# A change to a kernel

A Trainium2 kernel in raw Bass. Each change is traced through the code before it is run; then its result is given, and at the end why.

## The inputs

The reference program's inputs, by name, type and shape:

~~~text
r_x: float32 [1024, 2048]
ids: int32 [1024, 4]
tbl_0: float32 [1000000, 4]
tbl_1: float32 [10000, 4]
tbl_2: float32 [10000, 4]
tbl_3: float32 [100000, 4]
W_top1: float32 [2560, 512]
b_top1: float32 [512]
W_top2: float32 [512, 256]
b_top2: float32 [256]
W_top3: float32 [256, 1]
L0_rec_er_W1: float32 [2048, 2048]
L0_rec_er_b1: float32 [2048]
L0_rec_er_g1: float32 [2048]
L0_rec_er_be1: float32 [2048]
L0_rec_er_W2: float32 [2048, 2048]
L0_rec_er_b2: float32 [2048]
L0_rec_ei_W1: float32 [2048, 2048]
L0_rec_ei_b1: float32 [2048]
L0_rec_ei_g1: float32 [2048]
L0_rec_ei_be1: float32 [2048]
L0_rec_ei_W2: float32 [2048, 2048]
L0_rec_ei_b2: float32 [2048]
L0_rec_Wq_r: float32 [512, 512]
L0_rec_bq_r: float32 [512]
L0_rec_Wq_i: float32 [512, 512]
L0_rec_bq_i: float32 [512]
L0_rec_Wk_r: float32 [512, 512]
L0_rec_bk_r: float32 [512]
L0_rec_Wk_i: float32 [512, 512]
L0_rec_bk_i: float32 [512]
L0_rec_Wv_r: float32 [512, 512]
L0_rec_bv_r: float32 [512]
L0_rec_Wv_i: float32 [512, 512]
L0_rec_bv_i: float32 [512]
L0_rec_Wo_r: float32 [512, 512]
L0_rec_bo_r: float32 [512]
L0_rec_Wo_i: float32 [512, 512]
L0_rec_bo_i: float32 [512]
L0_rec_int_Wr: float32 [4, 512, 512]
L0_rec_int_Wi: float32 [4, 512, 512]
L0_rec_meas_Mr: float32 [512, 512]
L0_rec_meas_Mi: float32 [512, 512]
L0_rec_post_W: float32 [512, 512]
L0_rec_post_b: float32 [512]
L0_rec_post_g: float32 [512]
L0_rec_post_be: float32 [512]
~~~

## The kernel

This version passes the check below. Parts that the changes do not touch are left out, as marked.

~~~python
from contextlib import ExitStack
import concourse.bass as bass
import concourse.mybir as mybir
F32 = mybir.dt.float32
F32R = mybir.dt.float32r
BF16 = mybir.dt.bfloat16
U32 = mybir.dt.uint32
ACT = mybir.ActivationFunctionType
ALU = mybir.AluOpType
AX = mybir.AxisListType
P = 128
TOK = 1024
IN, HID, D, N, OUT = 2048, 2048, 512, 4, 512
# ... lines 14 to 18 left out
W = 512
TT = TOK // P
# ... lines 21 to 24 left out
CHUNKS_A = 2 * HID // W + 1
# ... lines 26 to 30 left out
COL_PG = COL_BC + 8 * KD
COL_PBE = COL_PG + KD
# ... lines 33 to 78 left out
def phase_first_layers(nc, g):
    s = Stage(nc, "a")
    XRAW = 4
    with s.ctx:
# ... lines 83 to 88 left out
        bias = s.sb("bias", [P, CHUNKS_A * W])
# ... lines 90 to 105 left out
        def _(sp):
            sp.dma_start(bias[:, :], g.row1.rearrange("c n -> (c n)").partition_broadcast(P)).then_inc(bias_in, 16)
# ... lines 108 to 138 left out
        def _(dve):
# ... lines 140 to 143 left out
            def evacuate(c):
                for t in range(TT):
# ... lines 146 to 148 left out
                    dve.tensor_tensor(hst[:, t, :], g.ps[:, t, :], bias[:, bass.ts(c, W)],
                                      ALU.add).then_inc(bank_read, 1)
# ... lines 151 to 192 left out
def phase_second_layers(nc, g):
# ... lines 194 to 197 left out
    with s.ctx:
# ... lines 199 to 238 left out
        def _(pool):
# ... lines 240 to 247 left out
            for br in range(2):
# ... lines 249 to 253 left out
                with pool.Fori(0, KD) as k:
                    for pair in range(2):
                        for half in range(2):
                            for h, t, done, sent in ((0, shi, s_hi, st_hi), (1, slo, s_split, st_lo)):
                                pool.wait_ge(done, br * (4 * CH) + k * 8 + (4 * pair + 2 * half + 2 + 4 * h))
                                dst = g.s_scr.rearrange(
                                        "e h c p k n b -> p e h c k (n b)")[
                                    :, br:br + 1, h, half * (W // GB):(half + 1) * (W // GB), bass.ds(k, 1),
                                    2 * pair * GB:2 * pair * GB + 2 * GB]
# ... lines 263 to 269 left out
        def _(act):
# ... lines 271 to 275 left out
            def s_high(br, c):
                for b in range(4):
# ... lines 278 to 281 left out
                    act.activation(shi[:, b // 2, :, b % 2, :], acc[b].rearrange("p (g b) -> p g b", b=GB), ACT.Identity,
                                   bias=b2[:, b % 2:b % 2 + 1]).then_inc(s_hi, 1)
# ... lines 284 to 287 left out
            act.activation(rstd[:, :], mv[:, :, 1], ACT.Sqrt, bias=g.eps_ln[:, :]).then_inc(std_done, 1)
            for br in range(2):
                for j in range(ST):
                    w_high(br * CH, j)
                    for k in (2 * j, 2 * j + 1):
# ... lines 293 to 296 left out
                        act.activation(gf[:, k % 2, :], g.ps[:, 2 * (k % 2):2 * (k % 2) + 2, :].rearrange("p a n -> p (a n)"),
                                       ACT.Gelu, bias=gain_shift(br, 1, k),
                                       scale=gain_shift(br, 0, k)).then_inc(gelu_done, 1)
# ... lines 300 to 314 left out
        def _(dve):
# ... lines 316 to 322 left out
            def s_low(br, c):
                chunk_bias(br * CH + c)
                dve.wait_ge(b2_ready, br * CH + (c + 1))
                for b in range(4):
# ... lines 327 to 329 left out
                    dve.scalar_tensor_tensor(out=slo[:, b // 2, :, b % 2, :],
                                             in0=acc[b].rearrange("p (g b) -> p g b", b=GB),
                                             scalar=b2[:, b % 2:b % 2 + 1],
                                             in1=shi[:, b // 2, :, b % 2, :].bitcast(F32), op0=ALU.add,
# ... lines 334 to 425 left out
def phase_attention(nc, g):
# ... lines 427 to 430 left out
    GH = NG * 2
    NP = 8 * KD
    TR = 6
    M_Q, M_K, M_V, M_O = 0, 2, 4, 6
    with s.ctx:
# ... lines 436 to 447 left out
        mag = s.sb("mag", [P, KD, GH, N])
# ... lines 449 to 468 left out
        summed = s.sem("summed")
        masked = s.sem("masked")
        picked = s.sem("picked")
        mag_done = s.sem("mag_done")
# ... lines 473 to 552 left out
        def _(act):
            def q_evac(b, m):
# ... lines 555 to 557 left out
                for e in range(2):
                    for h in range(2):
                        ins = act.activation(qs[half(e), m % 2, h, :], b_q[half(h), e * C:(e + 1) * C], ACT.Identity,
                                             bias=bcol(M_Q + e, m, half(h)))
                    ins.then_inc(q_read, 1)
            def square(b, m):
                for h in range(2):
                    act.wait_ge(scored, b * 8 + (2 * m + h + 1))
                    if not isinstance(b, int) or 4 * b + m >= 1:
                        act.wait_ge(summed, b * 4 + m)
                    act.activation(sq[:, h, :], b_sc[:, h, :], ACT.Square).then_inc(squared, 1)
# ... lines 569 to 573 left out
            def o_high(b, m):
# ... lines 575 to 577 left out
                for e in range(2):
                    for h in range(2):
                        x = COL_BVH + 2 * m + h
                        ins = act.activation(ohi[half(h), m, e, :], b_pm[half(e), h * C:(h + 1) * C], ACT.Identity,
                                             bias=g.cols[half(e), x:x + 1])
# ... lines 583 to 589 left out
            def magnitude(b):
# ... lines 591 to 593 left out
                act.activation(mag[:, :, :, :], mg2[:, :, :, :], ACT.Sqrt, scale=1.0 / HD,
                               bias=g.tiny_hd[:, :]).then_inc(mag_done, 1)
# ... lines 596 to 600 left out
            def a_high(b, m):
                act.wait_ge(wo_full, b * 4 + (m + 1))
                act.wait_ge(stored[m % 2], b * 128 + 64 * (m // 2 + 1))
                for e in range(2):
                    act.activation(by_state(ahi[:, m % 2, e, :]), by_group(b_vo[:, m % 2, e * C:(e + 1) * C]), ACT.Identity,
                                   bias=bcol(M_O + e, m)).then_inc(a_hi, 1)
# ... lines 607 to 643 left out
        def _(dve):
            def k_evac(b, m):
# ... lines 646 to 648 left out
                for h in range(2):
                    for e, part, at_half, sign in K_PARTS:
                        ins = dve.tensor_scalar(ks[half(at_half), m % 2, h, part, :], b_k[half(h), m % 2, e * C:(e + 1) * C],
                                                bcol(M_K + e, m, half(h)), float(sign), ALU.add, ALU.mult)
                    ins.then_inc(k_read[h], 1)
            def pick(b, m):
# ... lines 655 to 658 left out
                dve.tensor_tensor(m2[:, :].rearrange("p (h c) -> p h c", h=2), sqv[:, 0], sqv[:, 1], ALU.add).then_inc(summed, 1)
                sqv = m2[:, :].rearrange("p (g c) -> p g c", g=GH)
                mask = g.mask[:, :, :].rearrange("p n b -> p (n b)").unsqueeze(1).to_broadcast([P, GH, P])
                dve.wait_ge(summed, b * 4 + (m + 1))
                dve.tensor_tensor(sqv, sqv, mask, ALU.mult).then_inc(masked, 1)
                dve.wait_ge(masked, b * 4 + (m + 1))
                if not isinstance(b, int) or b >= 1:
                    dve.wait_ge(mag_done, b)
                dve.tensor_reduce(mg2[:, m, :, :].rearrange("p g n -> p (g n)"),
                                  m2[:, :].rearrange("p (x b) -> p x b", b=GB), AX.X, ALU.add).then_inc(picked, 1)
            def shift(b):
                dve.wait_ge(mag_done, b + 1)
                if not isinstance(b, int) or b >= 1:
                    dve.wait_ge(dif_done, b)
                dve.tensor_reduce(top[:, :, :].rearrange("p k g -> p (k g)"),
                                  mag[:, :, :, :].rearrange("p k g n -> p (k g) n"), AX.X, ALU.max).then_inc(top_done, 1)
                dve.wait_ge(top_done, b + 1)
                dve.tensor_tensor(dif[:, :, :, :].rearrange("p k g n -> p (k g) n"),
                                  mag[:, :, :, :].rearrange("p k g n -> p (k g) n"),
                                  top[:, :, :].rearrange("p k g -> p (k g)").unsqueeze(2).to_broadcast([P, KD * GH, N]),
                                  ALU.subtract).then_inc(dif_done, 1)
            def total(b):
                dve.wait_ge(exp_done, b + 1)
                dve.tensor_reduce(tot[:, :, :].rearrange("p k g -> p (k g)"),
                                  ex[:, :, :, :].rearrange("p k g n -> p (k g) n"), AX.X, ALU.add).then_inc(tot_done, 1)
# ... lines 684 to 697 left out
            def o_low(b, m):
                dve.wait_ge(o_hi, b * 8 + (2 * m + 2))
                for e in range(2):
                    for h in range(2):
                        ins = dve.scalar_tensor_tensor(
                            out=olo[half(h), m, e, :], in0=b_pm[half(e), h * C:(h + 1) * C],
                            scalar=bcol(M_V + e, m, half(h)), in1=ohi[half(h), m, e, :].bitcast(F32),
                            op0=ALU.add, op1=ALU.subtract)
                    ins.then_inc(o_split, 1)
            def a_low(b, m):
                dve.wait_ge(stored[m % 2], b * 128 + 64 * (m // 2 + 1))
                dve.wait_ge(a_hi, b * 8 + (2 * m + 2))
                for e in range(2):
                    for gr in range(NG):
                        ins = dve.scalar_tensor_tensor(
                            out=by_state(alo[:, m % 2, e, :])[:, gr], in0=by_group(b_vo[:, m % 2, e * C:(e + 1) * C])[:, gr],
                            scalar=bcol(M_O + e, m), in1=by_state(ahi[:, m % 2, e, :].bitcast(F32))[:, gr],
                            op0=ALU.add, op1=ALU.subtract)
# ... lines 716 to 863 left out
def phase_finish(nc, g):
# ... lines 865 to 868 left out
    LEAST = 1e-34
    FLOOR = 2e-38
    HELPED = [(0, 1)]
    WEIGHED = {(0, 1): 0, (0, 2): 1, (0, 3): 1, (1, 2): 2, (1, 3): 2, (2, 3): 2}
    TAKES = sum(WEIGHED[p] for p in HELPED)
    STEPS = 2 + 1 + 6 + 2 * (6 - len(HELPED)) + 3 + sum(WEIGHED.values()) - TAKES
    W_MR, W_MI, W_POST, W_T1, W_T2 = 0, KD, 2 * KD, 3 * KD, 4 * KD
    with s.ctx:
# ... lines 877 to 884 left out
        sqi = s.sb("sqi", [P, 2, W])
        mag = s.sb("mag", [P, N, W])
        inv = s.sb("inv", [P, N, W])
        cs = s.sb("cs", [P, 2, N, W])
        zero = s.sb("zero", [P, N, W], BF16)
# ... lines 890 to 897 left out
        k01 = s.sb("k01", [P, 2])
# ... lines 899 to 912 left out
        z = sqi[:, 0, :]
        yt, yj = sqi[:, 1, 0:TOP2], sqi[:, 1, TOP2:]
# ... lines 915 to 921 left out
        emb_in = s.sem("emb_in")
        k_made = s.sem("k_made")
        a_loaded = [s.sem(f"a_loaded{i}") for i in range(2)]
        negated = s.sem("negated")
        multiplied = s.sem("multiplied")
        squared = s.sem("squared")
        summed = s.sem("summed")
        mag_done = s.sem("mag_done")
        seeded = s.sem("seeded")
# ... lines 931 to 978 left out
        def zeroth(t):
            return isinstance(t, int) and t == 0
        def done_units(t, n):
            return t * N + (N + n + 1)
        def p_of(i, j):
            return pc[:, 0, :] if (i, j) in HELPED else tt[:, 0, :]
        @block.sync
        def _(sp):
            def load(t, n):
                if not zeroth(t) or n >= 2:
                    sp.wait_ge(multiplied, t * 8 + (2 * n - 2))
                for half in range(P // BT):
                    src = g.a_scr[bass.ds(t * (P // BT) + half, 1), n].rearrange("o p v k t -> p (o v k) t")
                    sp.dma_start(ax[:, n % 2, :, :, half * BT:(half + 1) * BT].bitcast(F32).rearrange(
                        "p v k t -> p (v k) t"), src).then_inc(a_loaded[n % 2], 16)
            def piece(i):
                if i >= TR:
                    sp.wait_ge(w_split, i - TR + 1)
                sp.dma_start(wraw[:, i % NP, :], g.w_pieces[PC_INT + i]).then_inc(w_loaded[i % TR], 16)
            def store(t):
                sp.wait_ge(scaled, t + 1)
                sp.dma_start(g.sup_scr[bass.ds(t, 1)].rearrange("o p a n -> p (o a n)"),
                             sup[:, :, :].rearrange("p a n -> p (a n)")).then_inc(stored, 16)
            def sup_back(t):
                sp.wait_ge(stored, 16 * (t + 1))
                if t >= 2:
                    sp.wait_ge(s_turned, 2 * (t - 1))
                sp.dma_start(e_sup[t % 2].rearrange("p a k x -> p (a k x)"),
                             g.sup_scr[t].rearrange("p a n -> p (a n)")).then_inc(sup_in[t % 2], 16)
            def top_x(t):
                if t >= 2:
                    sp.wait_ge(r_turned, t - 1)
                sp.dma_start(tx[t % 2], g.h_scr[CHUNKS_A - 1, t]).then_inc(tx_in[t % 2], 16)
            sp.dma_start(ids[:, :, :], g.ids.rearrange("(t p) f -> p t f", p=P)).then_inc(ids_in, 16)
            load(0, 0)
            for i in range(NP):
                piece(i)
                if i == 2 * KD:
                    load(0, 1)
            load(0, 2)
            load(0, 3)
            for n in range(N):
                load(1, n)
            with sp.Fori(2, LAST) as t:
                for n in range(N):
                    load(t, n)
                store(t - 2)
            for n in range(3):
                load(LAST, n)
            for i in range(NP, NP + 2 * KD):
                piece(i)
            load(LAST, 3)
            store(LAST - 2)
            sp.wait_ge(multiplied, LAST * 8 + 6)
            sup_back(0)
            for i in range(NP + 2 * KD, NP + 4 * KD):
                piece(i)
            top_x(0)
            top_x(1)
            sp.dma_start(row, g.row2.rearrange("o n -> (o n)").partition_broadcast(P)).then_inc(row_in, 16)
            sp.wait_ge(multiplied, LAST * 8 + 8)
            sup_back(1)
            sup_back(2)
            for i in range(NP + 4 * KD, NP + N_TOP):
                piece(i)
            store(LAST - 1)
            sup_back(3)
            sup_back(4)
            sup_back(5)
            top_x(2)
            store(LAST)
            sup_back(6)
            top_x(3)
            sup_back(7)
            for t in range(4, TT):
                top_x(t)
            done = g.out.rearrange("(t p) o -> p (t o)", p=P)
            sp.wait_ge(y_done, LAST)
            sp.dma_start(done[:, 0:LAST], y[:, 0:LAST], allow_slow_non_contiguous=True).then_inc(out_done, 16)
            sp.wait_ge(y_done, TT)
            sp.dma_start(done[:, LAST:TT], y[:, LAST:TT], allow_slow_non_contiguous=True).then_inc(out_done, 16)
            sp.wait_ge(out_done, 32)
        @block.gpsimd
# ... lines 1062 to 1068 stand in the diff
                    pool.tensor_tensor(cs[:, :, 2:4, :], cs[:, :, 0:2, :], cs[:, :, 2:4, :], ALU.add).then_inc(folded, 1)
                else:
                    pool.wait_ge(folded, t * 2 + 1)
                    pool.wait_ge(stored, t * 16)
                    pool.tensor_tensor(sup[:, :, :], cs[:, :, 2, :], cs[:, :, 3, :], ALU.add).then_inc(folded, 1)
            def cosine(t, i, j):
                x = HELPED.index((i, j))
                pool.wait_ge(unit, done_units(t, j))
                if (i, j) == (0, 1):
                    if not zeroth(t):
                        if TAKES:
                            pool.wait_ge(taken, t * TAKES)
                        pool.wait_ge(w_begun, t * N)
                elif (i, j) == (0, 2):
                    pool.wait_ge(w_begun, t * N + 2)
                else:
                    pool.wait_ge(taken, t * TAKES + 1)
                    pool.wait_ge(w_begun, t * N + 3)
                for part in range(2):
                    pool.tensor_tensor(pc[:, part, :], cs[:, part, i, :], cs[:, part, j, :], ALU.mult).then_inc(helped, 1)
                pool.wait_ge(helped, t * (3 * len(HELPED)) + (3 * x + 2))
                pool.tensor_tensor(pc[:, 0, :], pc[:, 0, :], pc[:, 1, :], ALU.add).then_inc(helped, 1)
# ... lines 1091 to 1104 stand in the diff
            pool.wait_ge(ids_in, 16)
            for t in range(TT):
                for f, tbl in enumerate((g.tbl_0, g.tbl_1, g.tbl_2, g.tbl_3)):
                    pool.indirect_dma_start(
                        out=emb[:, t, f * N:(f + 1) * N], out_offset=None, in_=tbl,
                        in_offset=bass.IndirectOffsetOnAxis(ap=ids[:, t, f:f + 1].bitcast(U32), axis=0)).then_inc(emb_in, 16)
            body(0, True)
            body(1, False)
            with pool.Fori(2, TT) as t:
                body(t, False)
            fold(LAST, 0)
            fold(LAST, 1)
        @block.scalar
        def _(act):
            def pieces(i0, i1):
                for i in range(i0, i1):
                    act.wait_ge(w_loaded[i % TR], 16 * (i // TR + 1))
                    act.activation(whi[:, i % NP, :], wraw[:, i % NP, :], ACT.Copy).then_inc(w_hi, 1)
            def negate(t, n):
                act.wait_ge(a_loaded[n % 2], t * 64 + (n // 2) * 32 + 32)
                if not zeroth(t) or n >= 2:
                    act.wait_ge(multiplied, t * 8 + (2 * n - 2))
                for h in range(2):
                    act.activation(ng[:, n % 2, h, :, :], f32(ax[:, n % 2, 2 + h, :, :]), ACT.Copy,
                                   scale=-1.0).then_inc(negated, 1)
            def squares(t, n):
                act.wait_ge(multiplied, t * 8 + (2 * n + 2))
                if not zeroth(t):
# ... lines 1133 to 1151 stand in the diff
                act.activation(st[:, :], emb[:, bass.ds(t, 1), :].rearrange("p o x -> p (o x)"), ACT.Copy).then_inc(st_in, 1)
            def begin(t, i, j):
                act.wait_ge(st_in, t + 1)
                act.wait_ge(p_made, t * 3 + j)
                act.wait_ge(unit, done_units(t, j))
                for a, b in ((i, j), (j, i)) if j == 1 else ((i, j),):
                    act.activation(inv[:, b, :], p_of(i, j), ACT.Identity, scale=st[:, a * N + b:a * N + b + 1],
                                   bias=st[:, b * N + b:b * N + b + 1]).then_inc(w_begun, 1)
            def length(t):
                act.wait_ge(folded, t * 2 + 2)
                if isinstance(t, int) and t == LAST:
                    junk = cs[:, 0, 0:2, :]
                else:
                    junk = sqi[:, :, :]
                    act.wait_ge(newton, t + 2)
                act.activation(junk, sup[:, :, :], ACT.Square, accum_out=nrm[:, 0:1]).then_inc(len_done, 1)
                act.wait_ge(len_done, t * 2 + 1)
                act.activation(nrm[:, 1:2], nrm[:, 0:1], ACT.Sqrt, bias=g.tiny[:, :]).then_inc(len_done, 1)
            def scale(t):
                act.wait_ge(len_inv, t + 1)
                act.activation(sup[:, :, :], sup[:, :, :], ACT.Copy, scale=nrm[:, 2:3]).then_inc(scaled, 1)
            def body(t, first):
                squares(t, 0)
                magnitude(t, 0)
# ... lines 1176 to 1197 stand in the diff
                    if t >= 2:
                        act.wait_ge(measured, 2 * (t - 1))
                    hi = turned(t, x if sign > 0 else 2)[0]
                    act.activation(hi, g.ps[:, B_SUP + x, :], ACT.Copy, scale=float(sign)).then_inc(s_hi, 1)
            def square_m(t, part):
                act.wait_ge(measured, 2 * t + part + 1)
                if t >= 1:
                    act.wait_ge(m_summed, t)
                act.activation(sqm[:, part, :], g.ps[:, B_M + part, :], ACT.Square).then_inc(m_squared, 1)
            def amplitude(t):
                act.wait_ge(m_summed, t + 1)
                act.activation(amp, amp, ACT.Sqrt).then_inc(amp_done, 1)
            def amp_high(t):
                act.wait_ge(a_turned, t + 1)
                if t >= 1:
                    act.wait_ge(posted, t)
                act.activation(ahi, g.ps[:, B_POST, :], ACT.Copy).then_inc(a_hi, 1)
            def deviation(t):
                act.wait_ge(u_step, t * 3 + 2)
                act.activation(usd[:, 0:1], umv[:, 1:2], ACT.Sqrt, bias=g.eps_ln[:, :]).then_inc(sd_done, 1)
            def gelu(t):
                act.wait_ge(z_turned, t + 1)
                if t >= 1:
                    act.wait_ge(z_split, t)
                else:
                    act.wait_ge(newton, TT)
                for k in range(KD):
                    act.activation(z[:, k * P:(k + 1) * P], g.ps[:, B_TOP1, k * P:(k + 1) * P], ACT.Gelu,
                                   bias=g.cols[:, COL_PBE + k:COL_PBE + k + 1],
                                   scale=g.cols[:, COL_PG + k:COL_PG + k + 1]).then_inc(z_done, 1)
                act.wait_ge(z_done, t * KD + KD)
                if t >= 1:
                    act.wait_ge(top1, t)
                act.activation(zhi, z, ACT.Copy).then_inc(z_hi, 1)
            def relu(t):
                act.wait_ge(r_turned, t + 1)
                if t >= 1:
                    act.wait_ge(top2, t)
                act.activation(rhi, g.ps[:, B_TOP2, :], ACT.Relu).then_inc(r_hi, 1)
            negate(0, 0)
            pieces(0, 3 * KD)
            negate(0, 1)
            pieces(3 * KD, NP)
            act.wait_ge(k_made, 2)
            negate(0, 2)
            body(0, True)
            with act.Fori(1, LAST) as t:
                body(t, False)
            t = LAST
            squares(t, 0)
            magnitude(t, 0)
            negate(t, 3)
            squares(t, 1)
            magnitude(t, 1)
            pieces(NP, NP + KD)
            squares(t, 2)
            magnitude(t, 2)
            pieces(NP + KD, NP + 2 * KD)
            squares(t, 3)
            sup_high(0)
            magnitude(t, 3)
            seed(t)
            strengths(t)
            begin(t, 0, 1)
            length(t - 1)
            square_m(0, 0)
            begin(t, 0, 2)
            scale(t - 1)
            sup_high(1)
            begin(t, 0, 3)
            pieces(NP + 2 * KD, NP + 3 * KD)
            square_m(0, 1)
            amplitude(0)
            for e in range(1, TT + 3):
                if e == 4:
                    length(LAST)
                if e < TT:
                    square_m(e, 0)
                if e + 1 < TT:
                    sup_high(e + 1)
                if e - 1 < TT:
                    amp_high(e - 1)
                if 0 <= e - 2 < TT:
                    gelu(e - 2)
                if 0 <= e - 3 < TT:
                    relu(e - 3)
                if e == 1:
                    pieces(NP + 3 * KD, NP + N_TOP)
                if e == 4:
                    scale(LAST)
                if e < TT:
                    square_m(e, 1)
                    amplitude(e)
                if e - 1 < TT:
                    deviation(e - 1)
        @block.vector
        def _(dve):
            def pieces(i0, i1):
                for i in range(i0, i1):
                    dve.wait_ge(w_hi, i + 1)
                    dve.tensor_tensor(wlo[:, i % NP, :], wraw[:, i % NP, :], f32(whi[:, i % NP, :]),
                                      ALU.subtract).then_inc(w_split, 1)
            def inverse_length(b):
                dve.wait_ge(len_done, b * 2 + 2)
                dve.reciprocal(nrm[:, 2:3], nrm[:, 1:2]).then_inc(len_inv, 1)
            class Tile:
                def __init__(self, t, first):
                    self.t, self.first, self.done, self.takes = t, first, 0, 0
                def link(self, ins):
                    ins.then_inc(chain, 1)
                    self.done += 1
                    dve.wait_ge(chain, self.t * STEPS + self.done)
                def invert(self, n):
                    dve.wait_ge(mag_done, self.t * N + (n + 1))
                    if not self.first and n == 0:
# ... lines 1313 to 1319 stand in the diff
                                             op0=ALU.add, op1=ALU.mult).then_inc(newton, 1)
                    dve.wait_ge(newton, self.t + 1)
                def unit_vector(self, n):
                    if not self.first and n % 2 == 0:
                        dve.wait_ge(folded, self.t * 2 - (1 - n // 2))
                    dve.tensor_tensor(cs[:, :, n, :], g.ps[:, 2 * n:2 * n + 2, :],
                                      inv[:, n, :].unsqueeze(1).to_broadcast([P, 2, W]), ALU.mult).then_inc(unit, 1)
                def pair(self, i, j):
                    t, p = self.t, p_of(i, j)
                    self.link(dve.tensor_tensor(zz[:, :], zero[:, i, :], zero[:, j, :], ALU.add))
                    if (i, j) in HELPED:
                        dve.wait_ge(helped, t * (3 * len(HELPED)) + 3 * (HELPED.index((i, j)) + 1))
                    else:
                        dve.wait_ge(unit, done_units(t, j))
                        if (i, j) != (0, 2):
                            dve.wait_ge(w_begun, t * N + (3 if i == 0 else 4))
                        self.link(dve.tensor_tensor(tt[:, :, :], cs[:, :, i, :], cs[:, :, j, :], ALU.mult))
                        self.link(dve.tensor_tensor(p, p, tt[:, 1, :], ALU.add))
                    ins = dve.tensor_tensor(p, p, zz[:, :], ALU.add)
                    if i == 0:
                        ins.then_inc(p_made, 1)
                        dve.wait_ge(p_made, t * 3 + j)
                    else:
                        self.link(ins)
                def weigh(self, i, j, a, b):
                    dve.wait_ge(st_in, self.t + 1)
                    ins = dve.scalar_tensor_tensor(out=inv[:, b, :], in0=p_of(i, j),
                                                   scalar=st[:, a * N + b:a * N + b + 1],
                                                   in1=inv[:, b, :], op0=ALU.mult, op1=ALU.add)
                    if (i, j) in HELPED:
                        ins.then_inc(taken, 1)
                        self.takes += 1
                        dve.wait_ge(taken, self.t * TAKES + self.takes)
                    else:
                        self.link(ins)
# ... lines 1355 to 1366 stand in the diff
                    self.weigh(0, 2, 2, 0)
                def pairs_03(self):
                    self.pair(0, 3)
                    self.weigh(0, 3, 3, 0)
                    self.rescale(0, 1)
                def pairs_12(self):
                    self.pair(1, 2)
                    dve.wait_ge(w_begun, self.t * N + 3)
                    self.weigh(1, 2, 2, 1)
                    self.weigh(1, 2, 1, 2)
                def pairs_13(self):
                    self.pair(1, 3)
                    self.weigh(1, 3, 3, 1)
                    self.weigh(1, 3, 1, 3)
                    self.rescale(1, 2)
                def pairs_23(self):
                    self.pair(2, 3)
                    self.weigh(2, 3, 3, 2)
                    self.weigh(2, 3, 2, 3)
                    self.rescale(2, 4)
                def product(self):
                    dve.wait_ge(rescaled, self.t * 3 + 3)
                    dve.tensor_tensor(cs[:, :, :, :], cs[:, :, :, :], inv[:, :, :].unsqueeze(1).to_broadcast([P, 2, N, W]),
                                      ALU.mult).then_inc(weighed, 1)
# ... lines 1391 to 1400 stand in the diff
                tile.pairs_03()
                tile.pairs_12()
                tile.pairs_13()
                tile.pairs_23()
                tile.product()
            def sup_low(t):
                for x, sign in ((0, 1), (1, 1), (1, -1)):
                    hi, lo = turned(t, x if sign > 0 else 2)
                    dve.wait_ge(s_hi, t * 3 + (1 if x == 0 else 3))
                    if sign > 0:
                        ins = dve.tensor_tensor(lo, g.ps[:, B_SUP + x, :], f32(hi), ALU.subtract)
                    else:
                        ins = dve.scalar_tensor_tensor(out=lo, in0=g.ps[:, B_SUP + x, :], scalar=-1.0, in1=f32(hi),
                                                       op0=ALU.mult, op1=ALU.subtract)
                    ins.then_inc(s_split, 1)
            def sum_m(t):
                dve.wait_ge(m_squared, t * 2 + 2)
                if t >= 1:
                    dve.wait_ge(a_turned, t)
                dve.tensor_tensor(amp, sqm[:, 0, :], sqm[:, 1, :], ALU.add).then_inc(m_summed, 1)
            def amp_low(t):
                dve.wait_ge(a_hi, t + 1)
                dve.tensor_tensor(alo, g.ps[:, B_POST, :], f32(ahi), ALU.subtract).then_inc(a_split, 1)
            def normalise(t):
                dve.wait_ge(posted, t + 1)
                if t >= 1:
                    dve.wait_ge(z_turned, t)
                dve.tensor_tensor(u, g.ps[:, B_POST, :], row[:, 0:W], ALU.add).then_inc(u_read, 1)
                dve.wait_ge(u_read, t + 1)
                dve.bn_stats(ust[:, :], u).then_inc(u_step, 1)
                dve.wait_ge(u_step, t * 3 + 1)
                dve.bn_aggr(umv[:, :], ust[:, :]).then_inc(u_step, 1)
                dve.wait_ge(sd_done, t + 1)
                dve.reciprocal(usd[:, 1:2], usd[:, 0:1]).then_inc(u_step, 1)
                dve.wait_ge(u_step, t * 3 + 3)
                dve.tensor_scalar(u, u, umv[:, 0:1], usd[:, 1:2], ALU.subtract, ALU.mult).then_inc(u_ready, 1)
            def z_low(t):
                dve.wait_ge(z_hi, t + 1)
                dve.tensor_tensor(zlo, z, f32(zhi), ALU.subtract).then_inc(z_split, 1)
            def add_rx(t):
                dve.wait_ge(tx_in[t % 2], 16 * (t // 2 + 1))
                dve.wait_ge(top1, t + 1)
                dve.tensor_tensor(tx[t % 2], g.ps[:, B_TOP1, :], tx[t % 2], ALU.add).then_inc(t1_read, 1)
            def r_low(t):
                dve.wait_ge(r_hi, t + 1)
                dve.scalar_tensor_tensor(out=rlo, in0=g.ps[:, B_TOP2, :], scalar=0.0, in1=f32(rhi),
                                         op0=ALU.max, op1=ALU.subtract).then_inc(r_split, 1)
            def output(t):
                dve.wait_ge(top2, t + 1)
                dve.tensor_tensor(yt, g.ps[:, B_TOP2, 0:TOP2], row[:, W:W + TOP2], ALU.add).then_inc(y_step, 1)
                dve.wait_ge(y_step, t + 1)
                dve.scalar_tensor_tensor(out=yj, in0=yt, scalar=0.0, in1=row[:, W + TOP2:2 * W],
                                         op0=ALU.max, op1=ALU.mult, accum_out=y[:, t:t + 1]).then_inc(y_done, 1)
                dve.wait_ge(y_done, t + 1)
            pieces(0, NP)
            dve.wait_ge(emb_in, 16 * TT * N)
            body(0, True)
            body(1, False)
# ... lines 1459 to 1470 stand in the diff
            tile.pairs_03()
            pieces(NP + 2 * KD, NP + 3 * KD)
            sum_m(0)
            dve.wait_ge(row_in, 16)
            for e in range(1, TT + 3):
                if e == 4:
                    inverse_length(LAST)
                if e + 1 < TT:
                    sup_low(e + 1)
                if e - 1 < TT:
                    amp_low(e - 1)
                if 0 <= e - 2 < TT:
                    z_low(e - 2)
                if 0 <= e - 3 < TT:
                    r_low(e - 3)
                if e == 1:
                    pieces(NP + 3 * KD, NP + N_TOP)
                    tile.pairs_12()
                if e == 2:
                    tile.pairs_23()
                if e < TT:
                    sum_m(e)
                if e - 1 < TT:
                    normalise(e - 1)
                if 0 <= e - 2 < TT:
                    add_rx(e - 2)
                if 0 <= e - 3 < TT:
                    output(e - 3)
                if e == 1:
                    tile.pairs_13()
                if e == 2:
                    tile.product()
        @block.tensor
        def _(pe):
            def vectors(t, n, first):
# ... lines 1506 to 1516 stand in the diff
                                pe.wait_ge(w_split, w + 1)
                            a = ax[:, n % 2, :, k, :]
                            hi, lo = ((a[:, 0], a[:, 1]), (ng[:, n % 2, 0, k, :], ng[:, n % 2, 1, k, :]) if part == 0
                                      else (a[:, 2], a[:, 3]))[x]
                            mm = split3(pe.matmul, g.ps[:, 2 * n + part, :], hi, lo, whi[:, w, :], wlo[:, w, :],
                                        x == 0 and k == 0, x == 1 and k == KD - 1)
                    mm.then_inc(multiplied, 1)
            def turn_sup(t):
                pe.wait_ge(sup_in[t % 2], 16 * (t // 2 + 1))
                if t == 0:
                    pe.wait_ge(unit, done_units(LAST, 0))
                else:
                    pe.wait_ge(s_split, t * 3)
                for part in range(2):
                    for k in range(KD):
                        mm = pe.transpose(g.ps[:, B_SUP + part, k * P:(k + 1) * P], e_sup[t % 2][:, part, k, :], g.ident[:, :])
                    mm.then_inc(s_turned, 1)
            def measure(t, part):
                pe.wait_ge(w_split, NP + W_POST)
                pe.wait_ge(s_split, t * 3 + 3)
                if t == 0:
                    pe.wait_ge(unit, done_units(LAST, 1))
                else:
                    pe.wait_ge(m_squared, 2 * t - 1 + part)
                for i, (x, w) in enumerate(((0, W_MR), (2, W_MI)) if part == 0 else ((0, W_MI), (1, W_MR))):
                    hi, lo = turned(t, x)
                    for k in range(KD):
                        c = slice(k * P, (k + 1) * P)
                        mm = split3(pe.matmul, g.ps[:, B_M + part, :], hi[:, c], lo[:, c], whi[:, w + k, :], wlo[:, w + k, :],
                                    i == 0 and k == 0, i == 1 and k == KD - 1)
                mm.then_inc(measured, 1)
            def turn(src, bank, done):
                for k in range(KD):
                    mm = pe.transpose(g.ps[:, bank, k * P:(k + 1) * P], src[:, k * P:(k + 1) * P], g.ident[:, :])
                mm.then_inc(done, 1)
            def layer(bank, hi, lo, piece, done, width=W):
                for k in range(KD):
                    c = slice(k * P, (k + 1) * P)
                    if width == W:
                        wh, wl = whi[:, piece + k, :], wlo[:, piece + k, :]
                    else:
                        half = slice((k % 2) * width, (k % 2 + 1) * width)
                        wh, wl = whi[:, piece + k // 2, half], wlo[:, piece + k // 2, half]
                    mm = split3(pe.matmul, g.ps[:, bank, 0:width], hi[:, c], lo[:, c], wh, wl, k == 0, k == KD - 1)
                mm.then_inc(done, 1)
            def turn_amp(t):
                pe.wait_ge(amp_done, t + 1)
                if t == 0:
                    pe.wait_ge(unit, done_units(LAST, 2))
                else:
                    pe.wait_ge(u_read, t)
                turn(amp, B_POST, a_turned)
            def post(t):
                pe.wait_ge(w_split, NP + W_T1)
                pe.wait_ge(a_split, t + 1)
                layer(B_POST, ahi, alo, W_POST, posted)
            def turn_z(t):
                pe.wait_ge(u_ready, t + 1)
                if t == 0:
                    pe.wait_ge(unit, done_units(LAST, 2))
                else:
                    pe.wait_ge(t1_read, t)
                turn(u, B_TOP1, z_turned)
            def top_one(t):
                pe.wait_ge(w_split, NP + W_T2)
                pe.wait_ge(z_split, t + 1)
                layer(B_TOP1, zhi, zlo, W_T1, top1)
            def turn_r(t):
                pe.wait_ge(t1_read, t + 1)
                if t == 0:
                    pe.wait_ge(unit, done_units(LAST, 3))
                else:
                    pe.wait_ge(y_step, t)
                turn(tx[t % 2], B_TOP2, r_turned)
            def top_two(t):
                pe.wait_ge(w_split, NP + N_TOP)
                pe.wait_ge(r_split, t + 1)
                layer(B_TOP2, rhi, rlo, W_T2, top2, TOP2)
            pe.sem_inc(unit, N)
            for n in range(N):
# ... lines 1597 to 1620 left out
def build(nc, g):
    with ExitStack() as ctx:
        g.ps = ctx.enter_context(nc.psum_tensor("banks", [P, 8, W], F32))
        g.cols = ctx.enter_context(nc.sbuf_tensor("cols", [P, NCOL], F32))
# ... lines 1625 to 1629 left out
        g.tiny_hd = ctx.enter_context(nc.sbuf_tensor("tiny_hd", [P, 1], F32))
# ... lines 1631 to 1644 left out
    first = [e(b + "_W1").T.reshape(KI, P, 4, W)[:, :, c] for b in ("er", "ei") for c in range(4)]
# ... lines 1646 to 1698 left out
~~~

## The check

Each version is built for the chip and then run in the instruction-level simulator with its race detector on. The run must end, and the outputs must be finite and agree with the reference within bounds. A version can fail by a data race, a semaphore race, a deadlock, NaN or inf, wrong values, a read of memory that it has not written, or a refusal by the build. The simulator fills memory that was never written with NaN and refuses most reads of bytes that still belong to an earlier tile. The race detector takes semaphore waits and drains, with what follows from them, as order. Queue order serves between TensorE's matmuls and transposes, except in the row-tile case below; on another engine it does not order a compute instruction's write after an earlier compute instruction's read, whatever the distance. It also counts as data races, when nothing orders them, two engines on one PSUM bank and 32-partition quadrant, reads included; two matmuls from different row tiles of one tiling mode into one bank and quadrant; and two Pool instructions in which different Q7 cores both read or both write the same 16 partitions, the cores being counted from each operand's start partition. A wait on an engine's compute instruction covers its earlier compute instructions. Most reads of SBUF or PSUM bytes last written under another tensor's name are refused, padding included.

## Change 1, to the kernel above

~~~diff
--- before.py
+++ after.py
@@ -1062,7 +1062,7 @@
         def _(pool):
             def add_squares(t, n):
                 pool.wait_ge(squared, t * 8 + (2 * n + 2))
-                pool.tensor_tensor(mag[:, n, :], mag[:, n, :], sqi[:, n % 2, :], ALU.add).then_inc(summed, 1)
+                pool.tensor_tensor(sqi[:, n % 2, :], mag[:, n, :], sqi[:, n % 2, :], ALU.add).then_inc(summed, 1)
             def fold(t, i):
                 if i == 0:
                     pool.wait_ge(weighed, t + 1)
@@ -1091,14 +1091,12 @@
             def body(t, first):
                 add_squares(t, 0)
                 add_squares(t, 1)
+                add_squares(t, 2)
                 if not first:
                     fold(t - 1, 0)
-                add_squares(t, 2)
-                if not first:
                     fold(t - 1, 1)
-                cosine(t, 0, 1)
                 add_squares(t, 3)
-                for i, j in HELPED[1:]:
+                for i, j in HELPED:
                     cosine(t, i, j)
             pool.memset(k01[:, 0:1], FLOOR).then_inc(k_made, 1)
             pool.memset(k01[:, 1:2], 1.0).then_inc(k_made, 1)
@@ -1133,19 +1131,17 @@
                     act.wait_ge(rescaled, t * 3 - (2 - min(n, 2)))
                 act.activation(mag[:, n, :], g.ps[:, 2 * n, :], ACT.Square).then_inc(squared, 1)
                 if n >= 2:
-                    act.wait_ge(summed, t * N + (n - 1))
+                    act.wait_ge(mag_done, t * N + (n - 1))
                 elif not zeroth(t):
                     act.wait_ge(newton, t)
                 act.activation(sqi[:, n % 2, :], g.ps[:, 2 * n + 1, :], ACT.Square).then_inc(squared, 1)
             def magnitude(t, n):
                 act.wait_ge(summed, t * N + (n + 1))
-                act.activation(zero[:, n, :], mag[:, n, :], ACT.Relu, scale=-1.0 / LEAST, bias=k01[:, 1:2])
-                act.activation(mag[:, n, :], mag[:, n, :], ACT.Sqrt, bias=k01[:, 0:1]).then_inc(mag_done, 1)
+                act.activation(zero[:, n, :], sqi[:, n % 2, :], ACT.Relu, scale=-1.0 / LEAST, bias=k01[:, 1:2])
+                act.activation(mag[:, n, :], sqi[:, n % 2, :], ACT.Sqrt, bias=k01[:, 0:1]).then_inc(mag_done, 1)
             def seed(t):
                 act.wait_ge(mag_done, t * N + N)
-                act.activation(sqi[:, :, :], mag[:, 2:4, :], ACT.Abs_reciprocal_sqrt).then_inc(seeded, 1)
-                act.wait_ge(seeded, t * 2 + 1)
-                act.activation(sqi[:, :, :], sqi[:, :, :], ACT.Square).then_inc(seeded, 1)
+                act.activation(sqi[:, :, :], sqi[:, :, :], ACT.Abs_reciprocal_sqrt, bias=k01[:, 0:1]).then_inc(seeded, 1)
             def strengths(t):
                 if not zeroth(t):
                     act.wait_ge(rescaled, t * 3)
@@ -1176,22 +1172,22 @@
                 negate(t, 3)
                 squares(t, 1)
                 magnitude(t, 1)
+                negate(t + 1, 0)
                 squares(t, 2)
                 magnitude(t, 2)
-                negate(t + 1, 0)
                 squares(t, 3)
                 magnitude(t, 3)
                 seed(t)
                 strengths(t)
+                negate(t + 1, 1)
                 begin(t, 0, 1)
-                negate(t + 1, 1)
                 if not first:
                     length(t - 1)
                 begin(t, 0, 2)
+                negate(t + 1, 2)
                 if not first:
                     scale(t - 1)
                 begin(t, 0, 3)
-                negate(t + 1, 2)
             def sup_high(t):
                 for x, sign in ((0, 1), (1, 1), (1, -1)):
                     act.wait_ge(s_turned, t * 2 + x + 1)
@@ -1313,7 +1309,7 @@
                         dve.wait_ge(weighed, self.t)
                     self.link(dve.reciprocal(inv[:, n, :], mag[:, n, :]))
                 def refine(self):
-                    dve.wait_ge(seeded, self.t * 2 + 2)
+                    dve.wait_ge(seeded, self.t + 1)
                     self.link(dve.scalar_tensor_tensor(out=tt[:, :, :], in0=mag[:, 2:4, :], scalar=-1.0, in1=sqi[:, :, :],
                                                        op0=ALU.mult, op1=ALU.mult))
                     dve.scalar_tensor_tensor(out=inv[:, 2:4, :], in0=tt[:, :, :], scalar=2.0, in1=sqi[:, :, :],
@@ -1355,12 +1351,11 @@
                 def rescale(self, n0, n1):
                     n = slice(n0, n1)
                     dve.tensor_tensor(inv[:, n, :], inv[:, n, :], mag[:, n, :], ALU.mult).then_inc(rescaled, 1)
-                def pairs_0(self):
+                def units(self):
                     self.invert(0)
+                    self.unit_vector(0)
                     self.invert(1)
-                    self.unit_vector(0)
                     self.unit_vector(1)
-                    self.pair(0, 1)
                 def pairs_02(self):
                     self.pair(0, 2)
                     dve.wait_ge(w_begun, self.t * N + 2)
@@ -1391,10 +1386,11 @@
                     assert self.done == STEPS and self.takes == TAKES
             def body(t, first):
                 tile = Tile(t, first)
-                tile.pairs_0()
+                tile.units()
                 tile.refine()
                 tile.unit_vector(2)
                 tile.unit_vector(3)
+                tile.pair(0, 1)
                 tile.pairs_02()
                 if not first:
                     inverse_length(t - 1)
@@ -1459,12 +1455,13 @@
             with dve.Fori(2, LAST) as t:
                 body(t, False)
             tile = Tile(LAST, False)
-            tile.pairs_0()
+            tile.units()
             pieces(NP, NP + 2 * KD)
             sup_low(0)
             tile.refine()
             tile.unit_vector(2)
             tile.unit_vector(3)
+            tile.pair(0, 1)
             tile.pairs_02()
             inverse_length(LAST - 1)
             sup_low(1)
@@ -1506,11 +1503,9 @@
                 pe.wait_ge(a_loaded[n % 2], t * 64 + (n // 2) * 32 + 32)
                 pe.wait_ge(unit, t * N + (n + 1))
                 for part in range(2):
-                    if part == 0 and not first:
-                        pe.wait_ge(negated, t * 8 + (2 * n + 2))
                     for x in range(2):
-                        if part == 0 and first and x == 1:
-                            pe.wait_ge(negated, 2 * n + 2)
+                        if part == 0 and x == 1:
+                            pe.wait_ge(negated, t * 8 + (2 * n + 2))
                         for k in range(KD):
                             w = (2 * n + (x if part == 0 else 1 - x)) * KD + k
                             if part == 0 and first:
~~~

### Trace

1. The hunks.
- H1, pool `add_squares`: the sum goes to `sqi[:, n % 2, :]` instead of `mag[:, n, :]`; `summed`.
- H2, pool `body`: order becomes add 0, 1, 2, both folds, add 3, `cosine(t, 0, 1)`.
- H3, act `squares`: for n >= 2 the wait on `summed` becomes a wait on `mag_done`.
- H4, act `magnitude` reads `sqi`; `seed` is one `Abs_reciprocal_sqrt` in place on `sqi` with bias `k01`, one `seeded` per trip.
- H5, act `body`: the three `negate(t + 1, ·)` move earlier; `ng`, `multiplied`, `a_loaded`.
- H6, dve `refine` waits `seeded >= t + 1`.
- H7 to H9, dve: `pairs_0` becomes `units`; `pair(0, 1)` moves after `unit_vector(3)`.
- H10, pe: the wait on `negated` moves to x == 1 on every trip.

2. Values. With s = re² + im², `mag` = sqrt(s + FLOOR). The old seed was (1/sqrt(mag))² = 1/mag. The new seed reads `sqi[:, 0]` = s of n = 2 and `sqi[:, 1]` = s of n = 3, giving 1/sqrt(s + FLOOR) = 1/mag. The Newton step (−mag·y + 2)·y needs y ≈ 1/mag and gets it. `seeded` counts one per trip and H6 matches: 1 at t = 0, 8 at t = 7. `k01` is covered by `act.wait_ge(k_made, 2)`.

3. `sqi` and `mag`.
- The pool write to `sqi[:, n % 2]` waits `squared >= 8t + 2n + 2`, which covers the Square into it. `magnitude` waits `summed >= 4t + n + 1` before reading.
- Does `squares(t, 2)` overwrite `sqi[:, 0]` under `magnitude(t, 0)`? It waits `mag_done >= 4t + 1`, the Sqrt of n = 0, which also covers the earlier Relu. For n = 3 the value is 4t + 2, the Sqrt of n = 1.
- For n < 2, `newton >= t` covers `refine(t − 1)`, the last DVE reader, and through `seeded` the seed.
- The Sqrt overwrites `mag[:, n]` after the pool read: the `summed` wait orders it.
- The seed's in-place write follows `mag_done >= 4t + 4`, covering magnitudes 2 and 3.
- `length(t − 1)` writes junk into `sqi` after `newton >= (t − 1) + 2`, so after `refine(t)`. Junk against `squares(t + 1, 0)`: `length` itself waits `len_done >= 2t' + 1` on the junk Square. All these pairs are ordered.

4. Do the moved `negate` calls block? `negate(t+1, n)` waits `multiplied >= 8(t+1) + 2n − 2` and `a_loaded`.
- n = 0: 8t + 6, PE `vectors(t, 2)`, which needs `unit >= 4t + 3` (previous trip, given the initial `sem_inc(unit, N)`) and `negated` of (t, 2), issued in the previous body. `load(t+1, 0)` waits the same 8t + 6. It sits before `squares(t, 2)`, which waits that value anyway.
- n = 1: 8t + 8, already passed by `squares(t, 3)`.
- n = 2: 8(t+1) + 2, PE `vectors(t+1, 0)`, needing `unit >= 4t + 5`, which is `unit_vector(0)` of t, done. The load (t+1, 2) sits on SP after `store(t − 2)` inside the loop (t+1 >= 3), needing `scaled >= t − 1`, from `scale(t − 2)` in act body t − 1. It does not need `scale(t − 1)`, which now follows. For t = 6, `load(LAST, 2)` follows `store(4)`, from act body 5. Nothing circular appears.
The `negated` increments keep the order (t,3), (t+1,0), (t+1,1), (t+1,2), two each.

5. Pool and DVE order, for a cycle. The pool runs add 0, 1, 2, folds, add 3, cosine.
- `fold(t−1, 0)` waits `weighed >= t`, from `product` of t − 1, which needs only act body t − 1 and `cosine(t − 1)`.
- `unit_vector(0)` waits `folded >= 2t − 1`, so now needs `add_squares(t, 2)` first, hence `squares(t, 2)`. That needs `multiplied`, `rescaled >= 3t` (previous trip) and `mag_done >= 4t + 1`; no DVE work of trip t.
- `fold(t−1, 1)` waits `stored >= 16(t − 1)`: `store(t − 2)` follows `load(t, 3)`, which waits `multiplied >= 8t + 4`; for LAST it follows `piece(NP..NP + 2KD)` and `load(LAST, 3)`. Those pieces wait `w_split >= i − 5`. With NP the first index, piece NP + 6 needs `w_split >= NP + 1`, from DVE `pieces(NP, NP + 2 * KD)`, after `tile.units()` of LAST. `units` needs only fold 0 (`folded >= 13`) and `mag_done` of n = 0, 1. DVE pieces need `w_hi`: act `pieces(NP, NP + KD)` after `magnitude(LAST, 1)`, and `pieces(NP + KD, …)` after `magnitude(LAST, 2)`, needing `add_squares(LAST, 2)`, which precedes the folds. So the store issues and fold 1 completes, then add 3.
- `sup_low(0)` before `refine` needs act `sup_high(0)`, after `squares(LAST, 3)`, and PE `turn_sup(0)`, which waits `unit` of n = 0 and `sup_back(0)`, issued after `store(LAST − 2)`. No dependence on `pair(0, 1)`.
- `cosine` needs `unit_vector(1)`, which precedes `refine`; `refine` needs add 3, which precedes cosine. `begin(t, 0, 1)` waits `p_made` from the moved pair, after `unit_vector(3)`; `unit_vector(2)` waits `folded >= 2t`, available. The graph is acyclic.

6. PSUM banks. Act `squares(t, n)` reads banks 2n, 2n+1; DVE `unit_vector(n)` reads the same. n = 0, 1: `invert(n)` waits `mag_done`, which follows the squares through `summed`. n = 2, 3: `refine` waits `seeded`. With `unit_vector(0)` earlier, act is on banks 2 to 7 only. PE's next write waits `unit`.

7. `inv`. `begin(t, 0, 1)` overwrites `inv[:, 1]` and `inv[:, 0]` after `unit >= done_units(t, 1)`, covering both reads. `begin(t, 0, 2)` waits unit 2. `unit_vector(0)` reads `inv[:, 0]` after the `link` wait in `invert(0)`; `unit_vector(2)` after the `newton` wait.

8. `cs` writes. `unit_vector(1)` has no wait of its own; `cs[:, :, 1]` is read by fold 0, covered by `unit_vector(0)`'s wait earlier on the queue. `unit_vector(3)` likewise follows `folded >= 2t`.

9. `zz` and `tt`. `pair(0, 1)` links the `zz` write, then `pc += zz` waits `p_made >= 3t + 1` before `pair(0, 2)` rewrites `zz`. The first `zz` write of trip t follows linked instructions of t − 1. `zero[:, 0]`, `zero[:, 1]` are covered by `mag_done`. `pair(0, 2)` writes `tt` after `newton`; `refine` writes `tt` after `begin(t − 1, 0, 3)` read it: the seed follows on act, and a wait on it covers earlier act instructions. The link count is unchanged, so STEPS holds.

10. `pc`. `cosine` writes after `w_begun >= 4t` (TAKES = 0), covering `begin(t − 1, 0, 1)`. Pool neighbours: add 2 and fold 0 are adjacent, add 3 and cosine too. All operands span 128 partitions from 0, so each core keeps its own 16. Fold 1 reads `cs[:, :, 2]`, while cosine reads 0 and 1 after `unit`. Consecutive `add_squares` touch different slots or are separated by `squared`.

11. H10. At part 0, x = 0 the operands are `a[:, 0], a[:, 1]` only; `ng` is first read at x = 1, after `negated >= 8t + 2n + 2`. For t = 0 it equals the old 2n + 2. The call loop of `vectors` is left out.

12. Weighing. No race, cycle or wrong count turned up. What remains is numeric: the seed now takes inputs down to 2e-38, and the Trainium skill does not say the valid range of `Abs_reciprocal_sqrt`; the old `magnitude` fed the same value to Sqrt, and the result there is about 7e18, finite. The riskiest new access is the Square into `sqi[:, n % 2]` over the read in `magnitude`, closed by `act.wait_ge(mag_done, t * N + (n - 1))`. The forecast is a pass.

Verdict before the run: it passes the check (chance of passing: 80 in 100).

### Result

The version failed with a data race.

~~~text
RaceCondition: Single-core race (core 0)
READ(i_emb) without proper synchronization with prior op WRITE(i_emb) that updates i_emb_in to 16, but this READ only waited on i_emb_in >= 0. The prior op is SDMA packets on SWDGE queue 0 (qPoolDynamic) engines 0,1,2,3,4,5,6,7,8,9,10,11,12,13,14,15 (#168 on engine 0).
Prior Instruction I-7453 :  PL DMACopy out=[dt.float32@i_emb_set:[[128, 128], [1, 4]]] in=[dt.float32@tbl_0_set:[[4, 1000000], [1, 4]], dt.uint32@i_ids_set:[[32, 128], [1, 1]], R[Pool_last_index_7451]] queue=qPoolDynamic mode=Copy oob_is_err=True cce_op=AluOpType.bypass single_packet=False ant_dge_precooked=False  update:S[i_emb_in]+=16
Current Instruction I-7749 : ACT Activation out=[dt.float32@i_st_set:[[16, 128], [1, 16]]] in=[dt.float32@i_emb_set:[[128, 128], [1, 16]], 0, 1, 0] func=ActivationFunctionType.Copy  update:S[i_st_in]++1
~~~

## Trying a fix

The ACT read is the Copy from `emb` to `st` in `strengths`. It has counted none of `emb_in`; the named write is the first gather, from `tbl_0`. At t = 0 `strengths` has no wait. Before the change, `magnitude(0, 3)` waited `summed >= 4`, and `add_squares(0, 3)` followed `cosine(0, 1)`, which waited `unit`; DVE gives that only after `emb_in >= 16 * TT * N`. H2 put `cosine` behind add 3, so the count 4 no longer carries the gathers' completion. Later trips wait `rescaled >= 3t` and stay covered. The repair has to order all 32 gathers before the first Copy: a wait for 512 in `strengths` at t = 0. Moving `cosine` back would undo the reordering. The other first-trip users of DVE results, such as `begin`, wait on their own counts.

~~~diff
--- before.py
+++ after.py
@@ -1146,4 +1146,6 @@
                 if not zeroth(t):
                     act.wait_ge(rescaled, t * 3)
+                else:
+                    act.wait_ge(emb_in, 16 * TT * N)
                 act.activation(st[:, :], emb[:, bass.ds(t, 1), :].rearrange("p o x -> p (o x)"), ACT.Copy).then_inc(st_in, 1)
             def begin(t, i, j):
~~~

The 32 gathers give exactly 512, so the direct wait covers every one, and later trips follow it on ACT. The gathers need only `ids_in` and are issued before Pool's first body, so no cycle arises. The count is already used by DVE. The remaining risk is a second order that the old cosine placement carried, perhaps through a left-out alias, or the values of the new seed; the printed waits show neither. A pass is likely. Chance of passing: 87 in 100.

The patched version passed the check.

The patched version passed; it was not run on a chip. The run confirms that ordering the gathers before ACT's first copy clears the message, and no second fault showed. The patch cures the fault: it takes back no line of change 1 and adds one wait, on the first trip only. The DVE wait for the same count stays, although the printed DVE code reads `st` after `st_in`, not `emb`.

## Why change 1 failed

The deciding rule is in the Trainium skill, "DMA: Bandwidth & Descriptors": only the full semaphore count means that the data has landed. Before the change, ACT got that order indirectly, from DVE's wait through Pool's `cosine` and the later `add_squares(0, 3)`. A chip could therefore read stale `emb` in the failing version if the gathers ran late (not run).

The trace in hindsight. No step visited `strengths` or `emb`. Step 5 came closest: "`refine` needs add 3, which precedes cosine". It saw the swap of `add_squares(t, 3)` and `cosine`, but tested it only for a cycle. It never asked what `pool.wait_ge(unit, done_units(t, j))` had passed on through `summed` to ACT.

The printed code showed the gap. `strengths` skips its wait when `zeroth(t)`, it reads `emb`, and the only `emb_in` wait stands on DVE. Asking who orders that first read would have led back to the cut link. Step 5 even noted "no DVE work of trip t" behind `squares(t, 2)`, without extending that to n = 3.

Step 12's "No race, cycle or wrong count turned up" followed from this omission. One count in step 5 is also false: "`w_split >= i − 5`", with "piece NP + 6 needs `w_split >= NP + 1`". It takes `TR = 6` from `phase_attention`; the `TR` of `phase_finish` is not printed. With 6, `piece(NP + 6)` would wait for the split of piece NP, whose ACT copy comes after `negate(LAST, 3)`, which waits for `load(LAST, 3)`, queued on SP behind that piece. That is a deadlock, and the kernel above, with the same lines, passes. The patched version keeps these lines and passes too.

To carry over. When a reorder moves an increment ahead of a wait on the same queue, list what that wait passed on to everything downstream of the increment. Check first-trip reads of DMA-written buffers on engines that never wait on the DMA's semaphore themselves.
